# A change to a kernel

A Trainium2 kernel in Tile for eight cores. Each change is traced through the code before it is run; then its result is given, and at the end why.

## The inputs

From the reference program:

~~~python
kernel_name = 'mk_seq_preln_d1_jaxref_r8_e18716'
~~~

The reference program's inputs, by name, type and shape, before any split over the cores:

~~~text
L0_attn_x: bfloat16 [4, 512, 256]
L0_attn_Wqk: bfloat16 [256, 256]
L0_attn_bqk: bfloat16 [256]
L0_attn_Wv: bfloat16 [256, 256]
L0_attn_bv: bfloat16 [256]
L0_attn_Wu: bfloat16 [256, 256]
L0_attn_bu: bfloat16 [256]
L0_attn_Wo: bfloat16 [256, 256]
L0_attn_bo: bfloat16 [256]
L0_attn_ln_g: bfloat16 [256]
L0_attn_ln_b: bfloat16 [256]
L0_ffn_gate_kernel: bfloat16 [256, 8]
L0_ffn_w0_kernel: bfloat16 [8, 256, 512]
L0_ffn_w1_kernel: bfloat16 [8, 256, 512]
L0_ffn_wo_kernel: bfloat16 [8, 512, 256]
~~~

## The kernel

This version passes the check below. Lines that stand in the diff are not repeated here, as marked.

~~~python
import numpy as np
import ml_dtypes
import concourse.bass as bass
import concourse.tile as tile
from concourse import mybir
from concourse.libnrt import (
    PhysicalAddress,
    get_dma_mask_from_physical,
    logical_to_physical_core_id,
)
F32 = mybir.dt.float32
BF16 = mybir.dt.bfloat16
I32 = mybir.dt.int32
ALU = mybir.AluOpType
ACT = mybir.ActivationFunctionType
AX = mybir.AxisListType
ENG = mybir.EngineType
POOL = ENG.Pool
NE = 8
CAP = 96
EPS = 1e-5
def input_shard_spec():
    return {"L0_attn_x": (("core_a", "core_b"), "hbm", None)}
def kernel(tc, ins, outs):
    nc = tc.nc
    out = outs[0]
    x_d = ins["L0_attn_x"][0]
    p = np.arange(128)
    ident_np = np.eye(128)
    bd_np = 0.5 * (p[:, None] // 16 == p[None, :] // 16)
    rank_np = 2.0 * (p[:, None] < p[None, :]) + np.eye(128)
    odd_np = np.broadcast_to(2.0 * np.arange(CAP) + 1.0, (128, CAP))
    const_np = np.concatenate([ident_np, bd_np, rank_np, odd_np], axis=1).astype(ml_dtypes.bfloat16)
    const_d = nc.inline_tensor(const_np, name="consts")
    from contextlib import ExitStack
    with ExitStack() as ctx:
        cp = ctx.enter_context(tc.sbuf_pool(name="const", bufs=1))
        wp = ctx.enter_context(tc.sbuf_pool(name="work", bufs=1))
        hp = ctx.enter_context(tc.sbuf_pool(name="hbuf", bufs=2))
        psA = ctx.enter_context(tc.psum_pool(name="psA", bufs=1))
# ... lines 41 to 68 stand in the diff
        gk = cp.tile([128, 2, 8], BF16, name="gk")
# ... lines 70 to 130 stand in the diff
        for c in range(2):
            for t in range(2):
# ... lines 133 to 210 stand in the diff
            cc.remote_dma(
# ... lines 212 to 227 stand in the diff
        nc.vector.tensor_tensor(out=fl(qT[:]), in0=pq[:], in1=eq[:], op=ALU.max)
        tu = wp.tile([128, 512], F32, name="tu")
        u2 = wp.tile([128, 2, 256], F32, name="u2")
        nc.scalar.activation(tu[:], pu[:], ACT.Tanh, scale=0.5)
# ... lines 232 to 238 stand in the diff
                j = i * 2 + c
                nc.tensor.matmul(
                    pgc[:, j : j + 1], brow[0:1, 3 + i, c * 128 : (c + 1) * 128], ones[0:1, 0:1],
                    start=True, stop=True,
                )
        for c in range(2):
# ... lines 245 to 263 stand in the diff
                nc.tensor.transpose(
# ... lines 265 to 271 stand in the diff
                for hl in range(2):
                    nc.tensor.matmul(
                        pG[:, g * 8 : (g + 1) * 8], woT[:, c, g * 128 : (g + 1) * 128], gkh[:, hl, c, :],
                        start=(n == 0), stop=(n == 3),
# ... lines 276 to 298 stand in the diff
            ps = pb[:, t * 256 : (t + 1) * 256]
# ... lines 300 to 306 stand in the diff
            for c in range(2):
                for hl in range(2):
                    terms.append((xT[:, c, tk], gkh[:, hl, c, :]))
                    terms.append((bocol[:, c : c + 1].to_broadcast([128, 128]), gkh[:, hl, c, :]))
                    terms.append((ub[:, c, tk], Gh[:, hl, c, :]))
            for n, (a, b) in enumerate(terms):
                nc.tensor.matmul(
# ... lines 314 to 367 stand in the diff
            for g in range(2):
                for hl in range(2):
                    nc.tensor.matmul(
                        plg[:, t * 8 : (t + 1) * 8], w_[:, g, tk], Gh[:, hl, g, :],
                        start=(n == 0), stop=(n == 3),
                    )
                    n += 1
        for t in range(2):
            tk = slice(t * 128, (t + 1) * 128)
            for g in range(2):
# ... lines 378 to 383 stand in the diff
        for t in range(2):
            nc.vector.scalar_tensor_tensor(
                out=lg[:, t, :], in0=plg[:, t * 8 : (t + 1) * 8], scalar=rs16[:, t : t + 1],
                in1=lgx[:, t, :], op0=ALU.mult, op1=ALU.add,
            )
        for t in range(2):
            nc.vector.max(out=m8[:, t, :], in_=lg[:, t, :])
        for t in range(2):
# ... lines 392 to 416 stand in the diff
                for t in range(2):
                    eng.tensor_scalar(
                        out=S[:, t, e, :], in0=odd, scalar1=pos[:, t, e : e + 1], scalar2=None,
# ... lines 420 to 497 stand in the diff
                for m in range(4):
                    for c in range(2):
                        nc.tensor.matmul(
                            ps[:, m * CAP : (m + 1) * CAP], w[:, c, m * 128 : (m + 1) * 128], xg[:, c, e, :],
                            start=(c == 0), stop=(c == 1),
                        )
            sl = hp.tile([128, HC], BF16, name="sl")
# ... lines 505 to 537 stand in the diff
            ptr = bank(2, "ptr", BF16, 1024)
            pt = ptr[:, 0:512].rearrange("p (c n) -> p c n", c=2)
            for c in range(2):
                for t in range(2):
# ... lines 542 to 548 stand in the diff
                    p0, p1 = bank(4 + 2 * half, "q0"), bank(5 + 2 * half, "q1")
                    for ps, w in ((p0, w0[e]), (p1, w1[e])):
                        for i in range(2):
                            m = half * 2 + i
                            for c in range(2):
                                nc.tensor.matmul(
                                    ps[:, i * 256 : (i + 1) * 256], w[:, c, m * 128 : (m + 1) * 128],
                                    x2T[:, c, :], start=(c == 0), stop=(c == 1),
                                )
                    sD = hp.tile([128, 512], BF16, name="sD")
                    nc.scalar.activation(sD[:], p0[:], ACT.Silu)
                    nc.vector.tensor_tensor(
                        out=fl(hD[:, half * 2 : half * 2 + 2, :]), in0=p1[:], in1=sD[:], op=ALU.mult
                    )
                for t in range(2):
                    py = bank(0 if t else 2, "pyd")
                    for m in range(4):
                        nc.tensor.matmul(
                            py[:, 0:256], hD[:, m, t * 128 : (t + 1) * 128], w2[e][:, m, :],
                            start=(m == 0), stop=(m == 3),
                        )
                    nc.vector.scalar_tensor_tensor(
# ... lines 571 to 576 stand in the diff
            me = arm.pa.phys
# ... lines 578 to 595 stand in the diff
~~~

## The check

Each version is built for the chip and then run in the instruction-level simulator with its race detector on. The run must end, and the outputs must be finite and agree with the reference within bounds. A version can fail by a data race, a semaphore race, a deadlock, NaN or inf, wrong values, a read of memory that it has not written, or a refusal by the build. The simulator fills memory that was never written with NaN and refuses most reads of bytes that still belong to an earlier tile. Tile gives a tile its slot at its first write; tiles of one tag take their slots in the order in which the code first writes them, while other ready work may be reordered; a deadlock over slots is found when the kernel is built.

## Change 1, to the kernel above

~~~diff
--- before.py
+++ after.py
@@ -41,28 +41,37 @@
         def bank(i, name, dt=F32, cols=512):
             return psA.tile([128, cols], dt, name=name, tag=f"b{i}")
         recv = ctx.enter_context(tc.sbuf_pool(name="recv", bufs=1))
-        kv_mine = recv.tile([128, 2, 128], F32, name="kv_mine")
-        kv_other = recv.tile([128, 2, 128], F32, name="kv_other")
+        kv_mine = recv.tile([128, 258], BF16, name="kv_mine")
+        kv_other = recv.tile([128, 258], BF16, name="kv_other")
         res = recv.tile([128, 2, 256], BF16, name="res")
-        gath = recv.tile([128, 7, 2, 256], BF16, name="gath")
-        gz = gath[:].rearrange("p r t d -> p (r t d)").bitcast(I32)
+        gath = recv.tile([128, 2, 7, 256], BF16, name="gath")
+        ones = cp.tile([128, 512], BF16, name="ones")
+        nc.vector.memset(ones[:], 1.0)
+        gz = gath[:].rearrange("p t r d -> p (t r d)").bitcast(I32)
         nc.vector.memset(gz[:, 0:1024], 0)
         nc.gpsimd.memset(gz[:, 1024:], 0)
         ctx.enter_context(
             tc.manual_schedule(engines={ENG.PE, ENG.Activation, ENG.DVE, ENG.Pool, ENG.SP})
         )
         cc = ctx.enter_context(
-            tc.collective(replica_groups=[list(range(8))], shared_outs=[kv_other[:], gath[:]], sems=8)
+            tc.collective(replica_groups=[list(range(8))], shared_outs=[kv_other[:], gath[:]], sems=5)
         )
         s_kv, s_out = cc.sems[0], cc.sems[1:]
+        def fl(a):
+            return a.rearrange("p a b -> p (a b)")
+        def dummy(i, n):
+            d = bank(i, "dummy")
+            for _ in range(n):
+                nc.tensor.matmul(d[:], ones[:, 0:128], ones[:], start=True, stop=True)
+        warm = wp.tile([128, 1], F32, name="warm")
         x_sb = wp.tile([128, 2, 256], BF16, name="x_sb")
         nc.sync.dma_start(out=x_sb[:], in_=x_d.rearrange("(t p) d -> p t d", p=128))
         cst = cp.tile([128, 384 + CAP], BF16, name="cst")
         nc.scalar.dma_start(out=cst[:], in_=const_d[:, :])
         ident, mask, rnk, odd = cst[:, 0:128], cst[:, 128:256], cst[:, 256:384], cst[:, 384:]
         brow = cp.tile([1, 6, 256], BF16, name="brow")
-        def load_row(i, nm):
-            nc.scalar.dma_start(out=brow[:, i, :], in_=ins["L0_attn_" + nm][:].unsqueeze(0))
+        def load_row(eng, i, nm):
+            eng.dma_start(out=brow[:, i, :], in_=ins["L0_attn_" + nm][:].unsqueeze(0))
         wqv = cp.tile([128, 2, 512], BF16, name="wqv")
         wu = cp.tile([128, 2, 256], BF16, name="wu")
         wo = cp.tile([128, 2, 256], BF16, name="wo")
@@ -70,61 +79,107 @@
         wr = lambda nm: ins["L0_attn_" + nm][:].rearrange("(c p) m -> p c m", p=128)
         nc.sync.dma_start(out=wqv[:, :, 0:256], in_=wr("Wqk"))
         nc.scalar.dma_start(out=wqv[:, :, 256:512], in_=wr("Wv"))
-        load_row(0, "bqk")
-        load_row(1, "bv")
+        load_row(nc.scalar, 0, "bqk")
+        load_row(nc.scalar, 1, "bv")
+        nc.scalar.activation(warm[:], ones[:, 0:1], ACT.Exp)
+        nc.sync.dma_start(out=wu[:], in_=wr("Wu"))
+        load_row(nc.sync, 2, "bu")
         nc.sync.dma_start(out=wo[:], in_=wr("Wo"))
-        nc.sync.dma_start(out=wu[:], in_=wr("Wu"))
+        load_row(nc.sync, 3, "bo")
+        load_row(nc.sync, 4, "ln_g")
+        load_row(nc.sync, 5, "ln_b")
         nc.sync.dma_start(
             out=gk[:], in_=ins["L0_ffn_gate_kernel"][:].rearrange("(c p) e -> p c e", p=128)
         )
-        load_row(2, "bu")
-        load_row(3, "bo")
-        load_row(4, "ln_g")
-        load_row(5, "ln_b")
         w0 = [cp.tile([128, 2, 512], BF16, name=f"w0_{e}") for e in range(NE)]
         w1 = [cp.tile([128, 2, 512], BF16, name=f"w1_{e}") for e in range(NE)]
         w2 = [cp.tile([128, 4, 256], BF16, name=f"w2_{e}") for e in range(NE)]
-        def load_expert(e):
-            for w, nm in ((w0, "w0"), (w1, "w1"), (w2, "wo")):
+        wl = [(w, nm, e) for e in range(NE) for w, nm in ((w0, "w0"), (w1, "w1"), (w2, "wo"))]
+        EARLY = 5
+        def load_w(lst):
+            for w, nm, e in lst:
                 nc.sync.dma_start(
                     out=w[e][:],
                     in_=ins[f"L0_ffn_{nm}_kernel"][e].rearrange("(c p) m -> p c m", p=128),
                 )
-        for e in range(3):
-            load_expert(e)
-        ones = cp.tile([128, 256], BF16, name="ones")
-        nc.vector.memset(ones[:], 1.0)
+        load_w(wl[:EARLY])
+        mhalf = cp.tile([128, 2], F32, name="mhalf")
+        nc.vector.memset(mhalf[:], -0.5)
         j256 = cp.tile([128, 128], BF16, name="j256")
         nc.vector.memset(j256[:], 1.0 / 256.0)
         twos = cp.tile([128, 128], BF16, name="twos")
         nc.vector.memset(twos[:], 2.0)
-        mhalf = cp.tile([128, 2], F32, name="mhalf")
-        nc.vector.memset(mhalf[:], -0.5)
-        warm = wp.tile([128, 1], F32, name="warm")
-        nc.scalar.activation(warm[:], ones[:, 0:1], ACT.Exp)
-        pw = bank(7, "pw")
-        for i in range(12):
-            nc.tensor.matmul(pw[:, 0:256], ones[:, 0:128], ones[:], start=True, stop=True)
-        def stats(src, mv, nm, t):
-            st = wp.tile([128, 6], F32, name=f"st{nm}{t}")
-            nc.vector.bn_stats(out=st[:], in_=src[:, t, :])
-            nc.vector.bn_aggr(out=mv[:, t, :], in_=st[:])
-        def rstd(mv, rs):
-            nc.vector.tensor_scalar(out=rs[:], in0=mv[:, :, 1], scalar1=EPS, scalar2=None, op0=ALU.add)
-            nc.gpsimd.tensor_tensor(out=rs[:], in0=rs[:], in1=mhalf[:], op=ALU.pow)
-        def normalise(src, dst, mv, rs):
-            for t in range(2):
-                nc.vector.tensor_scalar(
-                    out=dst[:, t, :], in0=src[:, t, :], scalar1=mv[:, t, 0:1], scalar2=rs[:, t : t + 1],
-                    op0=ALU.subtract, op1=ALU.mult,
-                )
+        dummy(6, 9)
+        def powhalf(out_, in_, eps):
+            nc.gpsimd.scalar_tensor_tensor(
+                out=out_, in0=in_, scalar=eps, in1=mhalf[:, 0 : out_.shape[1]], op0=ALU.add, op1=ALU.pow
+            )
         xn = wp.tile([128, 2, 256], BF16, name="xn")
         mv1 = wp.tile([128, 2, 2], F32, name="mv1")
         rs1 = wp.tile([128, 2], F32, name="rs1")
-        for t in range(2):
-            stats(x_sb, mv1, "a", t)
-        rstd(mv1, rs1)
-        normalise(x_sb, xn, mv1, rs1)
+        xnT = wp.tile([128, 2, 256], BF16, name="xnT")
+        for t in range(2):
+            st = wp.tile([128, 6], F32, name=f"st{t}")
+            nc.vector.bn_stats(out=st[:], in_=x_sb[:, t, :])
+            nc.vector.bn_aggr(out=mv1[:, t, :], in_=st[:])
+            powhalf(rs1[:, t : t + 1], mv1[:, t, 1:2], EPS)
+        pkv = [bank(4 + t, f"pkv{t}") for t in range(2)]
+        for t in range(2):
+            nc.tensor.matmul(
+                pkv[t][:], ones[0:1, 0:128], brow[0:1, 0:2, :].rearrange("o r d -> o (r d)"),
+                start=True, stop=False,
+            )
+        for t in range(2):
+            tk = slice(t * 128, (t + 1) * 128)
+            nc.vector.tensor_scalar(
+                out=xn[:, t, :], in0=x_sb[:, t, :], scalar1=mv1[:, t, 0:1], scalar2=rs1[:, t : t + 1],
+                op0=ALU.subtract, op1=ALU.mult,
+            )
+            pnr = bank(2 + t, f"pnr{t}", BF16, 1024)
+            pxn = pnr[:, 0:256].rearrange("p (c n) -> p c n", c=2)
+            for c in range(2):
+                nc.tensor.transpose(pxn[:, c, :], xn[:, t, c * 128 : (c + 1) * 128], ident)
+            if t == 0:
+                nc.scalar.activation(xnT[:, :, tk], pxn, ACT.Copy)
+            else:
+                nc.vector.tensor_copy(xnT[:, :, tk], pxn)
+        k_sb = wp.tile([128, 2, 256], BF16, name="k_sb")
+        v_sb = wp.tile([128, 2, 256], BF16, name="v_sb")
+        for t in range(2):
+            for c in range(2):
+                nc.tensor.matmul(
+                    pkv[t][:], xnT[:, c, t * 128 : (t + 1) * 128], wqv[:, c, :],
+                    start=False, stop=(c == 1),
+                )
+        for t in range(2):
+            ex = wp.tile([128, 256], F32, name=f"ex{t}")
+            th = wp.tile([128, 256], F32, name=f"th{t}")
+            nc.scalar.activation(ex[:], pkv[t][:, 0:256], ACT.Exp)
+            nc.scalar.activation(th[:], pkv[t][:, 256:512], ACT.Tanh, scale=0.5)
+            nc.vector.tensor_scalar(
+                out=ex[:], in0=ex[:], scalar1=1.0, scalar2=-1.0, op0=ALU.min, op1=ALU.add
+            )
+            nc.vector.tensor_tensor(out=k_sb[:, t, :], in0=pkv[t][:, 0:256], in1=ex[:], op=ALU.max)
+            nc.vector.scalar_tensor_tensor(
+                out=v_sb[:, t, :], in0=th[:], scalar=1.0, in1=pkv[t][:, 256:512],
+                op0=ALU.add, op1=ALU.mult,
+            )
+        pq = bank(7, "pq")
+        pu = bank(1, "pu")
+        def proj(ps, w, off, r):
+            for g in range(2):
+                cs = slice(g * 256, (g + 1) * 256)
+                nc.tensor.matmul(
+                    ps[:, cs], brow[0:1, r, g * 128 : (g + 1) * 128], ones[0:1, 0:256],
+                    start=True, stop=False,
+                )
+                for c in range(2):
+                    nc.tensor.matmul(
+                        ps[:, cs], w[:, c, off + g * 128 : off + (g + 1) * 128], xnT[:, c, :],
+                        start=False, stop=(c == 1),
+                    )
+        proj(pq, wqv, 0, 0)
+        proj(pu, wu, 0, 2)
         xT = wp.tile([128, 2, 256], BF16, name="xT")
         pxr = bank(2, "pxr", BF16, 1024)
         pxT = pxr[:, 0:512].rearrange("p (c n) -> p c n", c=2)
@@ -133,78 +188,23 @@
                 nc.tensor.transpose(
                     pxT[:, c, t * 128 : (t + 1) * 128], x_sb[:, t, c * 128 : (c + 1) * 128], ident
                 )
-        nc.scalar.activation(xT[:], pxT, ACT.Copy)
-        xnT = wp.tile([128, 2, 256], BF16, name="xnT")
-        pnr = bank(3, "pnr", BF16, 1024)
-        pxn = pnr[:, 0:512].rearrange("p (c n) -> p c n", c=2)
-        for t in range(2):
-            for c in range(2):
-                nc.tensor.transpose(
-                    pxn[:, c, t * 128 : (t + 1) * 128], xn[:, t, c * 128 : (c + 1) * 128], ident
-                )
-        nc.vector.tensor_copy(xnT[:, 0, :], pxn[:, 0, :])
-        nc.scalar.activation(xnT[:, 1, :], pxn[:, 1, :], ACT.Copy)
-        k_sb = wp.tile([128, 2, 256], BF16, name="k_sb")
-        v_sb = wp.tile([128, 2, 256], BF16, name="v_sb")
-        pkv = [bank(4 + t, f"pkv{t}") for t in range(2)]
-        for t in range(2):
-            nc.tensor.matmul(
-                pkv[t][:], ones[0:1, 0:128], brow[0:1, 0:2, :].rearrange("o r d -> o (r d)"),
-                start=True, stop=False,
-            )
-            for c in range(2):
-                nc.tensor.matmul(
-                    pkv[t][:], xnT[:, c, t * 128 : (t + 1) * 128], wqv[:, c, :],
-                    start=False, stop=(c == 1),
-                )
-        for t in range(2):
-            ex = wp.tile([128, 256], F32, name=f"ex{t}")
-            th = wp.tile([128, 256], F32, name=f"th{t}")
-            nc.scalar.activation(ex[:], pkv[t][:, 0:256], ACT.Exp)
-            nc.scalar.activation(th[:], pkv[t][:, 256:512], ACT.Tanh, scale=0.5)
-            nc.vector.tensor_scalar(
-                out=ex[:], in0=ex[:], scalar1=1.0, scalar2=-1.0, op0=ALU.min, op1=ALU.add
-            )
-            nc.vector.tensor_tensor(out=k_sb[:, t, :], in0=pkv[t][:, 0:256], in1=ex[:], op=ALU.max)
+        pk2 = bank(6, "pk2")
+        for g in range(2):
+            for t in range(2):
+                nc.tensor.matmul(
+                    pk2[:, g * 128 : (g + 1) * 128],
+                    k_sb[:, t, g * 128 : (g + 1) * 128],
+                    v_sb[:, t, g * 128 : (g + 1) * 128], start=(t == 0), stop=(t == 1),
+                )
+        ksf = wp.tile([128, 2], F32, name="ksf")
+        for g in range(2):
             nc.vector.scalar_tensor_tensor(
-                out=v_sb[:, t, :], in0=th[:], scalar=1.0, in1=pkv[t][:, 256:512],
-                op0=ALU.add, op1=ALU.mult,
-            )
-        pq = bank(7, "pq")
-        pu = bank(1, "pu")
-        def proj(ps, w, off, r):
-            for g in range(2):
-                cs = slice(g * 256, (g + 1) * 256)
-                nc.tensor.matmul(
-                    ps[:, cs], brow[0:1, r, g * 128 : (g + 1) * 128], ones[0:1, 0:256],
-                    start=True, stop=False,
-                )
-                for c in range(2):
-                    nc.tensor.matmul(
-                        ps[:, cs], w[:, c, off + g * 128 : off + (g + 1) * 128], xnT[:, c, :],
-                        start=False, stop=(c == 1),
-                    )
-        proj(pq, wqv, 0, 0)
-        pk2 = bank(6, "pk2")
-        for t in range(2):
-            for g in range(2):
-                nc.tensor.matmul(
-                    pk2[:, t * 256 + g * 128 : t * 256 + (g + 1) * 128],
-                    k_sb[:, t, g * 128 : (g + 1) * 128],
-                    v_sb[:, t, g * 128 : (g + 1) * 128], start=True, stop=True,
-                )
-        proj(pu, wu, 0, 2)
-        kv1 = wp.tile([128, 2, 128], F32, name="kv1")
-        nc.vector.tensor_tensor(
-            out=kv1[:], in0=pk2[:, 0:256].rearrange("p (g m) -> p g m", g=2),
-            in1=mask.unsqueeze(1).to_broadcast([128, 2, 128]), op=ALU.mult,
-        )
-        kv2 = wp.tile([128, 2, 128], F32, name="kv2")
-        nc.vector.tensor_tensor(
-            out=kv2[:], in0=pk2[:, 256:512].rearrange("p (g m) -> p g m", g=2),
-            in1=mask.unsqueeze(1).to_broadcast([128, 2, 128]), op=ALU.mult,
-        )
-        nc.vector.tensor_tensor(out=kv_mine[:], in0=kv1[:], in1=kv2[:], op=ALU.add)
+                out=kv_mine[:, g * 128 : (g + 1) * 128], in0=pk2[:, g * 128 : (g + 1) * 128], scalar=1.0,
+                in1=mask, op0=ALU.mult, op1=ALU.mult, accum_out=ksf[:, g : g + 1],
+            )
+        nc.vector.tensor_scalar(
+            out=kv_mine[:, 256:258], in0=ksf[:], scalar1=-1.0 / 256.0, scalar2=None, op0=ALU.mult
+        )
         for arm in tc.SwitchCoreId([POOL], n=128):
             me = arm.pa.phys
             pa = PhysicalAddress.from_phys(me ^ 1)
@@ -212,16 +212,13 @@
                 kv_other[:], kv_mine[:], remote_sem=s_kv, pid=pa.pnc, routing_id=pa.rid,
                 dma_engine_mask=get_dma_mask_from_physical(me, me ^ 1),
             )
-        for e in range(3, NE):
-            for w in (w0, w1, w2):
-                nc.vector.memset(w[e][0:1, 0, 0:2], 0.0)
-        for e in range(3, NE):
-            load_expert(e)
+        for w, nm, e in wl[EARLY:]:
+            nc.vector.memset(w[e][0:1, 0, 0:2], 0.0)
+        load_w(wl[EARLY:])
         cc.wait_inc(s_kv, 16, acquire=[kv_other[:]])
         eq = wp.tile([128, 512], F32, name="eq")
         nc.scalar.activation(eq[:], pq[:], ACT.Exp)
         qT = wp.tile([128, 2, 256], BF16, name="qT")
-        fl = lambda a: a.rearrange("p a b -> p (a b)")
         nc.vector.tensor_scalar(
             out=eq[:], in0=eq[:], scalar1=1.0, scalar2=-1.0, op0=ALU.min, op1=ALU.add
         )
@@ -232,7 +229,6 @@
         nc.vector.scalar_tensor_tensor(
             out=fl(u2[:]), in0=tu[:], scalar=1.0, in1=pu[:], op0=ALU.add, op1=ALU.mult
         )
-        nc.scalar.activation(warm[:], ones[:, 0:1], ACT.Silu)
         pgc = bank(0, "pgc")
         for i in range(3):
             for c in range(2):
@@ -245,19 +241,8 @@
             nc.tensor.matmul(pgc[:, 6:14], j256[:], gk[:, c, :], start=(c == 0), stop=(c == 1))
         cols = wp.tile([128, 14], F32, name="cols")
         nc.scalar.activation(cols[:], pgc[:, 0:14], ACT.Copy)
-        bocol = wp.tile([128, 2], BF16, name="bocol")
-        nc.gpsimd.tensor_copy(bocol[:], cols[:, 0:2])
-        gkc = wp.tile([128, 2, 8], F32, name="gkc")
-        gkh = wp.tile([128, 2, 2, 8], BF16, name="gkh")
-        def split(src, dst):
-            nc.gpsimd.tensor_copy(dst[:, 0], src[:])
-            nc.gpsimd.tensor_tensor(out=dst[:, 1], in0=src[:], in1=dst[:, 0], op=ALU.subtract)
-        nc.gpsimd.tensor_tensor(
-            out=gkc[:], in0=gk[:], in1=cols[:, 6:14].unsqueeze(1).to_broadcast([128, 2, 8]), op=ALU.subtract
-        )
-        split(gkc, gkh)
         woT = wp.tile([128, 2, 256], BF16, name="woT")
-        pwr = bank(2, "pwr", BF16, 1024)
+        pwr = bank(3, "pwr", BF16, 1024)
         pwT = pwr[:, 0:512].rearrange("p (c n) -> p c n", c=2)
         for c in range(2):
             for g in range(2):
@@ -265,7 +250,31 @@
                     pwT[:, c, g * 128 : (g + 1) * 128], wo[:, g, c * 128 : (c + 1) * 128], ident
                 )
         nc.scalar.activation(woT[:], pwT, ACT.Copy)
-        pG = bank(3, "pG")
+        nc.scalar.activation(xT[:], pxT, ACT.Copy)
+        ug = wp.tile([128, 2, 256], F32, name="ug")
+        ub = wp.tile([128, 2, 256], BF16, name="ub")
+        def split(src, dst):
+            nc.gpsimd.tensor_copy(dst[:, 0], src[:])
+            nc.gpsimd.tensor_tensor(out=dst[:, 1], in0=src[:], in1=dst[:, 0], op=ALU.subtract)
+        bocol = wp.tile([128, 2], BF16, name="bocol")
+        gkc = wp.tile([128, 2, 8], F32, name="gkc")
+        gkh = wp.tile([128, 2, 2, 8], BF16, name="gkh")
+        nc.gpsimd.tensor_tensor(
+            out=gkc[:], in0=gk[:], in1=cols[:, 6:14].unsqueeze(1).to_broadcast([128, 2, 8]), op=ALU.subtract
+        )
+        split(gkc, gkh)
+        nc.gpsimd.tensor_copy(bocol[:], cols[:, 0:2])
+        for g in range(2):
+            nc.gpsimd.tensor_scalar(
+                out=ug[:, g, :], in0=u2[:, g, :], scalar1=cols[:, 2 + g : 3 + g], scalar2=8.0,
+                op0=ALU.mult, op1=ALU.mult,
+            )
+        for g in range(2):
+            nc.vector.tensor_scalar(
+                out=ub[:, g, :], in0=u2[:, g, :], scalar1=cols[:, 4 + g : 5 + g], scalar2=0.5,
+                op0=ALU.mult, op1=ALU.mult,
+            )
+        pG = bank(0, "pG")
         for g in range(2):
             n = 0
             for c in range(2):
@@ -276,23 +285,47 @@
                     )
                     n += 1
         Gf = wp.tile([128, 2, 8], F32, name="Gf")
+        Gh = wp.tile([128, 2, 2, 8], BF16, name="Gh")
         nc.scalar.activation(fl(Gf[:]), pG[:, 0:16], ACT.Copy)
-        Gh = wp.tile([128, 2, 2, 8], BF16, name="Gh")
         split(Gf, Gh)
-        ug = wp.tile([128, 2, 256], F32, name="ug")
-        ub = wp.tile([128, 2, 256], BF16, name="ub")
+        pot = [bank(4 + t, f"pot{t}") for t in range(2)]
+        po = [bank(6 + g, f"po{g}") for g in range(2)]
+        def out_mm(kv, first):
+            for t in range(2):
+                tk = slice(t * 128, (t + 1) * 128)
+                for h in range(2):
+                    nc.tensor.matmul(
+                        pot[t][:, 0:256], qT[:, h, tk], kv[:, 256 + h : 257 + h].to_broadcast([128, 256]),
+                        start=(first and h == 0), stop=False,
+                    )
+                for h in range(2):
+                    hs = slice(h * 128, (h + 1) * 128)
+                    nc.tensor.matmul(
+                        pot[t][:, hs], qT[:, h, tk], kv[:, hs], start=False, stop=(not first and h == 1)
+                    )
+            for g in range(2):
+                for h in range(2):
+                    nc.tensor.matmul(
+                        po[g][:, 0:256], kv[:, 256 + h : 257 + h].to_broadcast([128, 128]), qT[:, h, :],
+                        start=(first and h == 0), stop=False,
+                    )
+                nc.tensor.matmul(
+                    po[g][:, 0:256], kv[:, g * 128 : (g + 1) * 128], qT[:, g, :], start=False, stop=not first
+                )
+        out_mm(kv_mine, True)
+        out_mm(kv_other, False)
+        ssq = wp.tile([128, 2], F32, name="ssq")
+        rs16 = wp.tile([128, 2], F32, name="rs16")
+        for t in range(2):
+            junk = wp.tile([128, 256], F32, name=f"junk{t}")
+            nc.scalar.activation(junk[:], pot[t][:, 0:256], ACT.Square, accum_out=ssq[:, t : t + 1])
+        nc.scalar.activation(warm[:], ones[:, 0:1], ACT.Silu)
+        powhalf(rs16[:], ssq[:], 256.0 * EPS)
+        w_ = wp.tile([128, 2, 256], BF16, name="w_")
         for g in range(2):
-            nc.vector.tensor_scalar(
-                out=ub[:, g, :], in0=u2[:, g, :], scalar1=cols[:, 4 + g : 5 + g], scalar2=0.5,
-                op0=ALU.mult, op1=ALU.mult,
-            )
-        for g in range(2):
-            nc.vector.tensor_scalar(
-                out=ug[:, g, :], in0=u2[:, g, :], scalar1=cols[:, 2 + g : 3 + g], scalar2=8.0,
-                op0=ALU.mult, op1=ALU.mult,
-            )
+            nc.vector.tensor_tensor(out=w_[:, g, :], in0=po[g][:, 0:256], in1=ug[:, g, :], op=ALU.mult)
         xb = wp.tile([128, 2, 256], F32, name="xb")
-        pb = bank(4, "pb")
+        pb = bank(2, "pb")
         plx = bank(3, "plx")
         for t in range(2):
             tk = slice(t * 128, (t + 1) * 128)
@@ -300,7 +333,6 @@
             nc.tensor.matmul(ps, ones[0:1, 0:128], brow[0:1, 3, :], start=True, stop=False)
             for g in range(2):
                 nc.tensor.matmul(ps, ub[:, g, tk], wo[:, g, :], start=False, stop=(g == 1))
-        nc.vector.tensor_tensor(out=fl(xb[:]), in0=pb[:], in1=fl(x_sb[:]), op=ALU.add)
         for t in range(2):
             tk = slice(t * 128, (t + 1) * 128)
             terms = []
@@ -314,54 +346,10 @@
                     plx[:, t * 8 : (t + 1) * 8], a, b, start=(n == 0), stop=(n == len(terms) - 1)
                 )
         lgx = wp.tile([128, 2, 8], F32, name="lgx")
-        nc.scalar.activation(fl(lgx[:]), plx[:, 0:16], ACT.Copy)
-        KVc = wp.tile([128, 2, 256], BF16, name="KVc")
-        kvs = wp.tile([128, 2, 128], F32, name="kvs")
-        ks = wp.tile([128, 2], F32, name="ks")
-        for g in range(2):
-            nc.vector.scalar_tensor_tensor(
-                out=kvs[:, g, :], in0=kv_other[:, g, :], scalar=1.0, in1=kv_mine[:, g, :],
-                op0=ALU.mult, op1=ALU.add, accum_out=ks[:, g : g + 1],
-            )
-        nc.vector.tensor_scalar(
-            out=ks[:], in0=ks[:], scalar1=-1.0 / 256.0, scalar2=None, op0=ALU.mult
-        )
-        for g in range(2):
-            own, oth = slice(g * 128, (g + 1) * 128), slice((1 - g) * 128, (2 - g) * 128)
-            nc.vector.tensor_scalar(
-                out=KVc[:, g, own], in0=kvs[:, g, :], scalar1=ks[:, g : g + 1], scalar2=None, op0=ALU.add
-            )
-            nc.vector.tensor_scalar(
-                out=KVc[:, g, oth], in0=ones[:, 0:128], scalar1=ks[:, g : g + 1], scalar2=None, op0=ALU.mult
-            )
-        po = bank(6, "po")
-        for g in range(2):
-            for h in range(2):
-                nc.tensor.matmul(
-                    po[:, g * 256 : (g + 1) * 256], KVc[:, h, g * 128 : (g + 1) * 128], qT[:, h, :],
-                    start=(h == 0), stop=(h == 1),
-                )
-        ssq = wp.tile([128, 2], F32, name="ssq")
-        rs16 = wp.tile([128, 2], F32, name="rs16")
-        pot = bank(5, "pot")
-        for t in range(2):
-            tk = slice(t * 128, (t + 1) * 128)
-            ps = pot[:, t * 256 : (t + 1) * 256]
-            for g in range(2):
-                nc.tensor.matmul(ps, qT[:, g, tk], KVc[:, g, :], start=(g == 0), stop=(g == 1))
-            junk = wp.tile([128, 256], F32, name=f"junk{t}")
-            nc.scalar.activation(junk[:], ps, ACT.Square, accum_out=ssq[:, t : t + 1])
-        w_ = wp.tile([128, 2, 256], BF16, name="w_")
-        for g in range(2):
-            nc.vector.tensor_tensor(
-                out=w_[:, g, :], in0=po[:, g * 256 : (g + 1) * 256], in1=ug[:, g, :], op=ALU.mult
-            )
-        nc.vector.tensor_scalar(
-            out=rs16[:], in0=ssq[:], scalar1=256.0 * EPS, scalar2=None, op0=ALU.add
-        )
-        nc.gpsimd.tensor_tensor(out=rs16[:], in0=rs16[:], in1=mhalf[:], op=ALU.pow)
+        nc.vector.tensor_copy(fl(lgx[:]), plx[:, 0:16])
+        nc.vector.tensor_tensor(out=fl(xb[:]), in0=pb[:], in1=fl(x_sb[:]), op=ALU.add)
         plg = bank(0, "plg")
-        py1 = bank(7, "py1")
+        py1 = bank(1, "py1")
         for t in range(2):
             tk = slice(t * 128, (t + 1) * 128)
             n = 0
@@ -378,6 +366,7 @@
                 nc.tensor.matmul(
                     py1[:, t * 256 : (t + 1) * 256], w_[:, g, tk], wo[:, g, :], start=(g == 0), stop=(g == 1)
                 )
+        dummy(6, 3)
         lg = wp.tile([128, 2, 8], F32, name="lg")
         m8 = wp.tile([128, 2, 8], F32, name="m8")
         sel = wp.tile([128, 2, 8], BF16, name="sel")
@@ -392,25 +381,33 @@
             nc.vector.tensor_scalar(
                 out=sel[:, t, :], in0=lg[:, t, :], scalar1=m8[:, t, 1:2], scalar2=None, op0=ALU.is_ge
             )
-        x1 = wp.tile([128, 2, 256], F32, name="x1")
-        mv2 = wp.tile([128, 2, 2], F32, name="mv2")
-        rs2 = wp.tile([128, 2], F32, name="rs2")
-        for t in range(2):
-            nc.vector.scalar_tensor_tensor(
-                out=x1[:, t, :], in0=py1[:, t * 256 : (t + 1) * 256], scalar=rs16[:, t : t + 1],
-                in1=xb[:, t, :], op0=ALU.mult, op1=ALU.add,
-            )
-            stats(x1, mv2, "b", t)
-        rstd(mv2, rs2)
-        ppos = bank(3, "ppos")
+        ppos = bank(2, "ppos")
         nc.tensor.matmul(ppos[:, 0:8], rnk, sel[:, 0, :], start=True, stop=True)
         nc.tensor.matmul(ppos[:, 8:16], twos[:], sel[:, 0, :], start=True, stop=False)
         nc.tensor.matmul(ppos[:, 8:16], rnk, sel[:, 1, :], start=False, stop=True)
-        pcnt = bank(2, "pcnt")
+        pcnt = bank(3, "pcnt")
         for t in range(2):
             nc.tensor.matmul(pcnt[0:1, 0:8], ones[:, 0:1], sel[:, t, :], start=(t == 0), stop=(t == 1))
         pos = wp.tile([128, 2, 8], F32, name="pos")
         nc.scalar.activation(fl(pos[:]), ppos[:, 0:16], ACT.Copy)
+        x1 = wp.tile([128, 2, 256], F32, name="x1")
+        sx = wp.tile([128, 2], F32, name="sx")
+        nm = wp.tile([128, 2], F32, name="nm")
+        ss2 = wp.tile([128, 2], F32, name="ss2")
+        rs2 = wp.tile([128, 2], F32, name="rs2")
+        x2 = wp.tile([128, 2, 256], BF16, name="x2")
+        for t in range(2):
+            nc.vector.scalar_tensor_tensor(
+                out=x1[:, t, :], in0=py1[:, t * 256 : (t + 1) * 256], scalar=rs16[:, t : t + 1],
+                in1=xb[:, t, :], op0=ALU.mult, op1=ALU.add, accum_out=sx[:, t : t + 1],
+            )
+        nc.vector.tensor_scalar(out=nm[:], in0=sx[:], scalar1=-1.0 / 256.0, scalar2=None, op0=ALU.mult)
+        for t in range(2):
+            junk = wp.tile([128, 256], F32, name=f"junkb{t}")
+            nc.scalar.activation(
+                junk[:], x1[:, t, :], ACT.Square, bias=nm[:, t : t + 1], accum_out=ss2[:, t : t + 1]
+            )
+        powhalf(rs2[:], ss2[:], 256.0 * EPS)
         S = wp.tile([128, 2, 8, CAP], BF16, name="S")
         def build(eng, es):
             for e in es:
@@ -420,78 +417,60 @@
                         op0=ALU.is_equal,
                     )
         build(nc.vector, range(0, 4))
-        x2 = wp.tile([128, 2, 256], BF16, name="x2")
-        normalise(x1, x2, mv2, rs2)
-        build(nc.vector, range(4, 8))
+        for t in range(2):
+            nc.vector.tensor_scalar(
+                out=x2[:, t, :], in0=x1[:, t, :], scalar1=nm[:, t : t + 1], scalar2=rs2[:, t : t + 1],
+                op0=ALU.add, op1=ALU.mult,
+            )
+        build(nc.gpsimd, range(4, 8))
         z = wp.tile([128, 2, 8], F32, name="z")
         rh = wp.tile([128, 2], F32, name="rh")
         cmb2 = wp.tile([128, 2, 8], F32, name="cmb2")
-        nc.vector.tensor_scalar(out=rh[:], in0=rs2[:], scalar1=0.5, scalar2=None, op0=ALU.mult)
-        for t in range(2):
-            nc.vector.tensor_scalar(
+        cmbb = wp.tile([128, 2, 8], BF16, name="cmbb")
+        cnt = wp.tile([1, 9], I32, name="cnt")
+        cntf = wp.tile([1, 9], F32, name="cntf")
+        cov = wp.tile([128, 2, 8], F32, name="cov")
+        nc.gpsimd.tensor_scalar(out=rh[:], in0=rs2[:], scalar1=8.0, scalar2=None, op0=ALU.mult)
+        for t in range(2):
+            nc.gpsimd.tensor_scalar(
                 out=z[:, t, :], in0=lg[:, t, :], scalar1=m8[:, t, 0:1], scalar2=None, op0=ALU.subtract
             )
-            nc.vector.scalar_tensor_tensor(
+            nc.gpsimd.scalar_tensor_tensor(
                 out=z[:, t, :], in0=lg[:, t, :], scalar=m8[:, t, 1:2], in1=z[:, t, :],
                 op0=ALU.subtract, op1=ALU.add,
             )
-            nc.scalar.activation(z[:, t, :], z[:, t, :], ACT.Tanh, scale=rh[:, t : t + 1])
-        nc.vector.scalar_tensor_tensor(
-            out=cmb2[:], in0=z[:], scalar=1.0, in1=sel[:], op0=ALU.add, op1=ALU.mult
-        )
-        cmbb = wp.tile([128, 2, 8], BF16, name="cmbb")
-        nc.vector.tensor_copy(cmbb[:], cmb2[:])
-        cnt = wp.tile([1, 9], I32, name="cnt")
-        cntf = wp.tile([1, 9], F32, name="cntf")
-        nc.vector.tensor_copy(cntf[0:1, 0:8], pcnt[0:1, 0:8])
-        nc.vector.tensor_reduce(out=cntf[0:1, 8:9], in_=cntf[0:1, 0:8], axis=AX.X, op=ALU.max)
-        nc.vector.tensor_copy(cnt[:], cntf[:])
-        cov = wp.tile([128, 2, 8], F32, name="cov")
-        nc.vector.tensor_scalar(
-            out=cov[:], in0=pos[:], scalar1=2.0 * CAP, scalar2=0.5, op0=ALU.is_gt, op1=ALU.mult
-        )
-        nc.vector.tensor_tensor(out=cov[:], in0=cov[:], in1=cmb2[:], op=ALU.mult)
         xg = wp.tile([128, 2, 8, CAP], BF16, name="xg")
         HC = 4 * CAP
-        for half in range(2):
+        def gather(e0, e1, banks):
+            n = (e1 - e0) * CAP
             for c in range(2):
-                pg = bank(4 + half * 2 + c, f"pg{half}{c}")
+                pg = bank(banks[c], f"pg{e0}{c}")
                 for t in range(2):
                     nc.tensor.matmul(
-                        pg[:, 0:HC], x2[:, t, c * 128 : (c + 1) * 128],
-                        S[:, t, half * 4 : half * 4 + 4, :].rearrange("p e s -> p (e s)"),
+                        pg[:, 0:n], x2[:, t, c * 128 : (c + 1) * 128], fl(S[:, t, e0:e1, :]),
                         start=(t == 0), stop=(t == 1),
                     )
-                dst = xg[:, c, half * 4 : half * 4 + 4, :].rearrange("p e s -> p (e s)")
+                dst = fl(xg[:, c, e0:e1, :])
                 if c == 0:
-                    nc.scalar.activation(dst, pg[:, 0:HC], ACT.Copy)
+                    nc.scalar.activation(dst, pg[:, 0:n], ACT.Copy, scale=16.0)
                 else:
-                    nc.vector.tensor_copy(dst, pg[:, 0:HC])
+                    nc.vector.tensor_scalar(
+                        out=dst, in0=pg[:, 0:n], scalar1=16.0, scalar2=None, op0=ALU.mult
+                    )
         ST = wp.tile([CAP, 8, 256], BF16, name="ST")
-        pws = bank(0, "pws")
         wsl = wp.tile([CAP, 8], F32, name="wsl")
-        def scatter_prep():
-            for half in range(2):
-                pst = bank(2 + half, f"pst{half}", BF16, 1024)
-                for i in range(4):
-                    e = half * 4 + i
-                    for t in range(2):
-                        nc.tensor.transpose(
-                            pst[0:CAP, i * 256 + t * 128 : i * 256 + (t + 1) * 128], S[:, t, e, :], ident
-                        )
-                nc.scalar.activation(
-                    ST[:, half * 4 : half * 4 + 4, :].rearrange("p e n -> p (e n)"), pst[0:CAP, :], ACT.Copy
-                )
-            for e in range(NE):
+        psts = {}
+        def st_mm(half):
+            pst = psts[half] = bank(2 + half, f"pst{half}", BF16, 1024)
+            for i in range(4):
+                e = half * 4 + i
                 for t in range(2):
-                    nc.tensor.matmul(
-                        pws[0:CAP, e : e + 1], S[:, t, e, :], cmbb[:, t, e : e + 1],
-                        start=(t == 0), stop=(t == 1),
-                    )
-            nc.vector.tensor_scalar(
-                out=wsl[:], in0=pws[0:CAP, 0:8], scalar1=0.5, scalar2=None, op0=ALU.mult
-            )
-        hT = {}
+                    nc.tensor.transpose(
+                        pst[0:CAP, i * 256 + t * 128 : i * 256 + (t + 1) * 128], S[:, t, e, :], ident
+                    )
+        def st_evac(half):
+            nc.scalar.activation(fl(ST[:, half * 4 : half * 4 + 4, :]), psts[half][0:CAP, :], ACT.Copy)
+        hT, ys, pout = {}, {}, []
         def up(e):
             p0, p1 = bank(4 + 2 * (e % 2), f"p0_{e}"), bank(5 + 2 * (e % 2), f"p1_{e}")
             for ps, w in ((p0, w0[e]), (p1, w1[e])):
@@ -505,33 +484,57 @@
             nc.scalar.activation(sl[:], p0[:, 0:HC], ACT.Silu)
             hT[e] = hp.tile([128, 4, CAP], BF16, name="hT")
             nc.vector.tensor_tensor(out=fl(hT[e][:]), in0=p1[:, 0:HC], in1=sl[:], op=ALU.mult)
-        pout = []
         def down(e):
             py = bank(0 if e % 2 else 2, f"py_{e}")
             for m in range(4):
                 nc.tensor.matmul(
                     py[0:CAP, 0:256], hT[e][:, m, :], w2[e][:, m, :], start=(m == 0), stop=(m == 3)
                 )
-            y = hp.tile([CAP, 256], BF16, name="y")
+            y = ys[e] = wp.tile([CAP, 256], BF16, name=f"y{e}")
             nc.scalar.activation(y[:], py[0:CAP, 0:256], ACT.Copy, scale=wsl[:, e : e + 1])
-            return y
-        def scatter(e, y):
+        def scatter(e, t):
+            nc.tensor.matmul(
+                pout[t][:, 0:256], ST[:, e, t * 128 : (t + 1) * 128], ys[e][:], start=(e == 0), stop=(e == 7)
+            )
+        st_mm(0)
+        dummy(0, 3)
+        gather(0, 2, (6, 7))
+        up(0)
+        st_evac(0)
+        gather(2, 4, (0, 1))
+        up(1)
+        for t in range(2):
+            nc.scalar.activation(z[:, t, :], z[:, t, :], ACT.Tanh, scale=rh[:, t : t + 1])
+        nc.gpsimd.scalar_tensor_tensor(
+            out=cmb2[:], in0=z[:], scalar=1.0, in1=sel[:], op0=ALU.add, op1=ALU.mult
+        )
+        nc.gpsimd.tensor_copy(cmbb[:], cmb2[:])
+        gather(4, 8, (0, 1))
+        nc.vector.tensor_copy(cntf[0:1, 0:8], pcnt[0:1, 0:8])
+        st_mm(1)
+        st_evac(1)
+        pws = bank(0, "pws")
+        for e in range(NE):
             for t in range(2):
                 nc.tensor.matmul(
-                    pout[t][:, 0:256], ST[:, e, t * 128 : (t + 1) * 128], y[:], start=(e == 0), stop=(e == 7)
-                )
-        up(0)
-        scatter_prep()
-        up(1)
-        ys = {}
+                    pws[0:CAP, e : e + 1], S[:, t, e, :], cmbb[:, t, e : e + 1],
+                    start=(t == 0), stop=(t == 1),
+                )
+        nc.vector.tensor_scalar(out=wsl[:], in0=pws[0:CAP, 0:8], scalar1=0.5, scalar2=None, op0=ALU.mult)
+        nc.gpsimd.tensor_scalar(
+            out=cov[:], in0=pos[:], scalar1=2.0 * CAP, scalar2=0.5, op0=ALU.is_gt, op1=ALU.mult
+        )
+        nc.gpsimd.tensor_tensor(out=cov[:], in0=cov[:], in1=cmb2[:], op=ALU.mult)
         pout += [bank(1, "pout0"), bank(3, "pout1")]
         for e in range(NE):
-            ys[e] = down(e)
+            down(e)
             if e + 2 < NE:
                 up(e + 2)
             if e >= 1:
-                scatter(e - 1, ys[e - 1])
-        scatter(NE - 1, ys[NE - 1])
+                scatter(e - 1, 0)
+            if e == 1:
+                nc.vector.tensor_reduce(out=cntf[0:1, 8:9], in_=cntf[0:1, 0:8], axis=AX.X, op=ALU.max)
+                nc.vector.tensor_copy(cnt[:], cntf[:])
         over = nc.values_load(cnt[0:1, 8:9], min_val=0, max_val=256)
         with tc.If(over > CAP):
             x2T = wp.tile([128, 2, 256], BF16, name="x2T")
@@ -542,7 +545,7 @@
                     nc.tensor.transpose(
                         pt[:, c, t * 128 : (t + 1) * 128], x2[:, t, c * 128 : (c + 1) * 128], ident
                     )
-            nc.vector.tensor_copy(x2T[:], pt)
+            nc.vector.tensor_scalar(out=x2T[:], in0=pt, scalar1=16.0, scalar2=None, op0=ALU.mult)
             for e in range(NE):
                 hD = hp.tile([128, 4, 256], BF16, name="hD")
                 for half in range(2):
@@ -571,6 +574,9 @@
                         out=x1[:, t, :], in0=py[:, 0:256], scalar=cov[:, t, e : e + 1], in1=x1[:, t, :],
                         op0=ALU.mult, op1=ALU.add,
                     )
+        scatter(NE - 1, 0)
+        for e in range(NE):
+            scatter(e, 1)
         for t in range(2):
             nc.vector.tensor_tensor(out=res[:, t, :], in0=pout[t][:, 0:256], in1=x1[:, t, :], op=ALU.add)
         for arm in tc.SwitchCoreId([POOL], n=512):
@@ -578,18 +584,22 @@
             rank = arm.logical % 8
             base = arm.logical - rank
             phys = [logical_to_physical_core_id(base + r, arm.node_id_4, trn_type="TRN2") for r in range(8)]
-            if rank == 0:
-                for r in range(1, 8):
-                    n = bin(get_dma_mask_from_physical(phys[r], me)).count("1")
-                    cc.wait_inc(s_out[r - 1], n, acquire=[gath[:, r - 1]])
-            else:
-                pa = PhysicalAddress.from_phys(phys[0])
-                cc.remote_dma(
-                    gath[:, rank - 1], res[:], remote_sem=s_out[rank - 1], pid=pa.pnc, routing_id=pa.rid,
-                    dma_engine_mask=get_dma_mask_from_physical(me, phys[0]),
-                )
-        ov = out[:].rearrange("b n d -> (b n) d").rearrange("(r t p) d -> p r t d", r=8, t=2)
-        nc.sync.dma_start(out=ov[:, 0], in_=res[:])
-        for r in range(1, 8):
-            eng = nc.sync if r % 2 == 0 else nc.scalar
-            eng.dma_start(out=ov[:, r], in_=gath[:, r - 1])
+            for t in range(2):
+                if rank == 0:
+                    for half, rs in ((0, range(1, 4)), (1, range(4, 8))):
+                        n = sum(bin(get_dma_mask_from_physical(phys[r], me)).count("1") for r in rs)
+                        cc.wait_inc(
+                            s_out[2 * t + half], n, acquire=[gath[:, t, rs[0] - 1 : rs[-1]]]
+                        )
+                else:
+                    pa = PhysicalAddress.from_phys(phys[0])
+                    cc.remote_dma(
+                        gath[:, t, rank - 1], res[:, t], remote_sem=s_out[2 * t + (rank >= 4)],
+                        pid=pa.pnc, routing_id=pa.rid,
+                        dma_engine_mask=get_dma_mask_from_physical(me, phys[0]),
+                    )
+        ov = out[:].rearrange("b n d -> (b n) d").rearrange("(r t p) d -> p t r d", r=8, t=2)
+        for t in range(2):
+            nc.sync.dma_start(out=ov[:, t, 0], in_=res[:, t])
+            nc.scalar.dma_start(out=ov[:, t, 1:4], in_=gath[:, t, 0:3])
+            nc.sync.dma_start(out=ov[:, t, 4:8], in_=gath[:, t, 3:7])
~~~

### Trace

1. The hunks, in the diff's order.
- Setup: `kv_*` become [128, 258] BF16, `gath` becomes [128, 2, 7, 256], `ones` widens to 512 and moves up, `sems=5`, and `dummy` is new.
- Loads: rows and weights are reordered, with `EARLY = 5`. `powhalf` runs on Pool.
- Front: per-half transposes in banks 2 and 3, the `pkv` bias issued early, `pk2` accumulated over t, `ksf` new.
- Middle: `pot` in banks 4 and 5, `po` in 6 and 7, `out_mm` twice. `bocol` and the splits are reordered on Pool, and `ug` moves there.
- Routing: `x2` is smaller by 16, and `z`, `cmb2`, `cov` and half of `S` move to Pool. `gather` comes in three parts.
- Tail: `ys` become eight tiles, `scatter` is split by t around the If, and the four output semaphores serve one t and one half of the ranks each.

2. Names and first writes. `ones` is memset before the first `dummy`, the warm Exp and the bias matmul. `mhalf` is memset on VectorE before `powhalf`, whose slice `mhalf[:, 0 : out_.shape[1]]` is 1 wide for `rs1` and 2 wide for `rs16` and `rs2`. `fl`, `warm`, `psts`, `ys` and `pout` are defined before use. `nm` becomes a tile only after the weight loads. `gz` still holds 1792 int32, wholly zeroed by the two memsets.

3. Weights. `wl[0:5]` is w0[0], w1[0], w2[0], w0[1], w1[1]; `wl[5:]` starts at w2[1] and ends at w2[7]. Is any tile loaded twice or never? The slices partition all 24. Each late tile is memset on VectorE and then overwritten by its DMA, a write-after-write on one tile that Tile tracks. Those memsets follow `kv_mine` and wait for nothing from SP.

4. Front banks. Bank 6 goes dummy, `pk2`, `po0`, dummy, pg, p0_1. Banks 4 and 5 take a bias with `start=True, stop=False`, then two matmuls with start=False. Could the transposes in between clear their bits? They write banks 2 and 3, and the Trainium skill's PSUM page confines a clear to the written bank. `pnr0` is evacuated by ScalarE, `pnr1` by VectorE. Bank 2's next tile `pxr` waits for the first copy, which no later PE instruction feeds. `pk2` runs g=0 with t=0,1, then g=1; the first group is complete before the second start clears bits.

5. `kv_mine`. The write is `in0=pk2...` in PSUM, `in1=mask` in SBUF, out BF16, `accum_out=ksf` F32: one PSUM input, and the sum stays in F32. Columns 0:256 come from g=0,1 and 256:258 from the tensor_scalar, so all 258 are written before the DMA. `kv_other` receives the same shape. Its readers move to the PE; `cc.wait_inc(s_kv, 16, acquire=[kv_other[:]])` is coded before `out_mm(kv_other, False)`, so the acquire still precedes the read. Nothing the peer sends depends on work behind this wait, so it cannot close a cycle.

6. `out_mm` by hand. For pot[0], h=0 with start writes 0:256, setting every bit; h=1 adds; then kv_h is added to columns 0:128 and 128:256. The second call never starts. This is the sum over both cores of q·kv_h in its own columns plus q·(-ks/256) everywhere, the removed `KVc` product distributed. po[g] gives the transposed value. Do open groups share a bank? pot0, pot1, po0 and po1 occupy four banks. Columns 0:128 of `pot` end on stop=False; the skill's PSUM page says `last_mm` behaves like 0 and allows a synchronised read of a partial sum, so the value is complete. The new rounding is BF16 on each half and on the mean, similar in size to that of the old BF16 `KVc`.

7. Order around the middle. PE: pgc, pwT, pG, out_mm, pb, plx, plg, py1. ScalarE: cols, woT, xT, Gf, Square. VectorE: ub, w_, lgx, xb, lg. Pool: gkc, gkh, bocol, ug, Gh. `pb` in bank 2 needs `xT` copied; `plx` in bank 3 needs woT. `w_` needs po and ug, both issued before plx. No engine waits on something behind itself.

8. Pool operands. All are SBUF tensors: `ssq`, `ss2`, `mv1`, `u2`, `cols`, `lg`, `m8`, `pos`, `cmb2`. None is PSUM, the access the skill's PSUM page forbids. `pcnt` stays with VectorE.

9. Scaling. `ss2` is the sum of squares about the mean, so rs2 = rstd/16 and x2 is the normal value over 16. Gather multiplies by 16 in both evacuations, as does x2T in the If. `rh = 8*rs2 = 0.5*rstd`, as before. The factors agree.

10. Routing banks. Bank 3: pcnt is copied into cntf after gather(4,8), and st_mm(1) reuses bank 3 after that read. Would VectorE reach the copy? Its preceding evacuations depend on gather(4,8), ahead of st_mm(1) on PE. Bank 0: plg, dummy, pg2, pg4, pws, py_1. Bank 1: pu, py1, pg2, pg4, pout0. gather(4,8) needs Pool's S[4:8], built before the z operations; Pool's later wait for Tanh is on ScalarE work queued after up(1), which needs only experts 0 to 3. The chain is acyclic.

11. Down loop. e=0 writes ys[0] from bank 2; e=1 uses bank 0 and runs scatter(0,0) with start; e=7 runs scatter(6,0). After the If, scatter(7,0) closes pout0 and eight matmuls fill pout1. Does the If disturb open pout0? It uses banks 0, 2, 4 to 7; pout is in 1 and 3. Eight separately named `ys` avoid slot reuse. hT with two buffers frees hT[e] in down(e), ahead of up(e+2). cnt[8] is computed at e=1, before values_load.

12. Output semaphores. Indices 2t+half are 0..3 and `sems[1:]` has four. Ranks 1-3 go to half 0, ranks 4-7 to half 1, matching `rank >= 4`. Can a wait be met by some senders only? n is the sum of every sender's mask count and each adds its share once, so only all of them meet it. Acquired slices are 0:3 and 3:7, which cover both output DMAs per t, and r-1 matches `ov[:, t, 1:4]` and 4:8.

13. Weighing. The riskiest new access is PE's direct read of `kv_other`, closed by the wait with its acquire; next are the shared output semaphores, closed by the full sum. Residual doubts are rounding near the top-2 choice, Pool's `scalar_tensor_tensor`, whose legality the Trainium skill does not state, and the half-closed stop flag. None leads to a shown failure, so the forecast is a pass.

Verdict before the run: it passes the check (chance of passing: 77 in 100).

### Result

The version was refused by the build.

~~~text
ValueError: I-196: Engine Pool is invalid for TensorScalarPtr instruction. Must be DVE. A scalar_tensor_tensor runs only on the Vector engine (DVE), and the compiler refuses the program. Use nc.vector.scalar_tensor_tensor
~~~

## Trying a fix

The message refuses a `TensorScalarPtr` on engine Pool and explains it: a `scalar_tensor_tensor` runs only on DVE. It gives no line of the kernel. Change 1 prints three such Pool calls: the one inside `powhalf`, which is traced first and serves `rs1`, `rs16` and `rs2`; the second operation on `z[:, t, :]`; and the one that makes `cmb2`. Before the change the pow was a Pool `tensor_tensor` behind a VectorE add, and the other two ran on `nc.vector`. Step 13 only left their legality as a doubt, and step 8 checked memories alone. A repair has to give all three results without a `scalar_tensor_tensor` on Pool. Splitting each into `tensor_scalar` and `tensor_tensor` on Pool keeps the moved work there and leaves VectorE's manual order unchanged, whereas moving them to `nc.vector` would put waits on Pool into that queue.

~~~diff
--- before.py
+++ after.py
@@ -112,7 +112,6 @@
         dummy(6, 9)
         def powhalf(out_, in_, eps):
-            nc.gpsimd.scalar_tensor_tensor(
-                out=out_, in0=in_, scalar=eps, in1=mhalf[:, 0 : out_.shape[1]], op0=ALU.add, op1=ALU.pow
-            )
+            nc.gpsimd.tensor_scalar(out=out_, in0=in_, scalar1=eps, scalar2=None, op0=ALU.add)
+            nc.gpsimd.tensor_tensor(out=out_, in0=out_, in1=mhalf[:, 0 : out_.shape[1]], op=ALU.pow)
         xn = wp.tile([128, 2, 256], BF16, name="xn")
         mv1 = wp.tile([128, 2, 2], F32, name="mv1")
@@ -434,10 +433,8 @@
         for t in range(2):
             nc.gpsimd.tensor_scalar(
-                out=z[:, t, :], in0=lg[:, t, :], scalar1=m8[:, t, 0:1], scalar2=None, op0=ALU.subtract
-            )
-            nc.gpsimd.scalar_tensor_tensor(
-                out=z[:, t, :], in0=lg[:, t, :], scalar=m8[:, t, 1:2], in1=z[:, t, :],
-                op0=ALU.subtract, op1=ALU.add,
-            )
+                out=z[:, t, :], in0=lg[:, t, :], scalar1=m8[:, t, 0:1], scalar2=m8[:, t, 1:2],
+                op0=ALU.subtract, op1=ALU.subtract,
+            )
+            nc.gpsimd.tensor_tensor(out=z[:, t, :], in0=z[:, t, :], in1=lg[:, t, :], op=ALU.add)
         xg = wp.tile([128, 2, 8, CAP], BF16, name="xg")
         HC = 4 * CAP
@@ -506,7 +503,6 @@
         for t in range(2):
             nc.scalar.activation(z[:, t, :], z[:, t, :], ACT.Tanh, scale=rh[:, t : t + 1])
-        nc.gpsimd.scalar_tensor_tensor(
-            out=cmb2[:], in0=z[:], scalar=1.0, in1=sel[:], op0=ALU.add, op1=ALU.mult
-        )
+        nc.gpsimd.tensor_scalar(out=cmb2[:], in0=z[:], scalar1=1.0, scalar2=None, op0=ALU.add)
+        nc.gpsimd.tensor_tensor(out=cmb2[:], in0=cmb2[:], in1=sel[:], op=ALU.mult)
         nc.gpsimd.tensor_copy(cmbb[:], cmb2[:])
         gather(4, 8, (0, 1))
~~~

No printed `scalar_tensor_tensor` is left on Pool. The pow and the product by `sel` keep their arithmetic; `z` becomes (lg - m0 - m1) + lg in F32, the same sum up to rounding. No tile is added and no engine changes, so the order stays free of cycles. The remaining risk is a fault hidden so far: Pool's `tensor_scalar` with per-partition scalars or `is_equal`, or the precision of the BF16 exchange near a top-2 choice. Chance of passing: 70 in 100.

The patched version passed the check.

The run confirms that the build accepts the split forms and that the check passes; the patched version was not run on a chip. It cures the fault for the check, keeps the moved work on Pool and gives up only the fused instructions. No run tested a hunk alone. The cause's "would put waits on Pool into that queue" holds directly for `z` only: `powhalf` on VectorE would wait for no Pool result at `rs1`, `rs16` or `rs2`, and `cmb2` would wait for ScalarE's Tanh.

## Why change 1 failed

The rule pairs instruction with engine and comes from the build's message; where the operands lie, their shapes and the order of the calls do not enter. Before the change, the printed lines issued `scalar_tensor_tensor` only on `nc.vector`, and Pool took the power by `tensor_tensor` with `op=ALU.pow`.

On a chip. The build refuses this version, so no program exists and nothing reaches a chip.

The trace in hindsight. Step 8 is true as far as it goes but stops short: it tested the Pool operands for memory only ("All are SBUF tensors"), not the instruction against the engine. Step 2 looked at `powhalf` and checked only that `mhalf` is written first and how wide its slice is. Step 13 did name Pool's `scalar_tensor_tensor` as an open doubt, then dismissed it with "None leads to a shown failure" and forecast a pass; that forecast is where the trace goes wrong.

The diff held a strong warning. The removed `rstd` kept its add on `nc.vector` and put only a `tensor_tensor` pow on `nc.gpsimd`; the removed `z` and `cmb2` lines used `nc.vector.scalar_tensor_tensor`. The change therefore introduced a new pairing of call and engine in three places.

To carry over. When a change moves a VectorE call to Pool, check that Pool accepts that instruction, apart from whether its operands avoid PSUM: `scalar_tensor_tensor` is refused there, while `tensor_scalar` and `tensor_tensor` with the operators used here were built.
